# A change to a kernel

A Trainium2 kernel in raw Bass. Each change is traced through the code before it is run; then its result is given, and at the end why.

## The inputs

From the reference program:

~~~python
kernel_name = 'mk_gnn_resnorm_d2_gnn_r32_e9f945'
~~~

The reference program's inputs, by name, type and shape:

~~~text
x: float32 [3125, 128]
src: int32 [100000]
dst: int32 [100000]
edge_attr_16: float32 [100000, 16]
edge_weight: float32 [100000]
node_vec1: float32 [3125, 1]
L0_gnn_w_enc: float32 [128, 128]
L0_gnn_b_enc: float32 [128]
L0_gnn_g_enc: float32 [128]
L0_gnn_be_enc: float32 [128]
L0_gnn_w_time: float32 [32, 1]
L0_gnn_b_time: float32 [32]
L0_gnn_g_time: float32 [32]
L0_gnn_be_time: float32 [32]
L0_gnn_wm: float32 [2, 160, 320]
L0_gnn_bm: float32 [2, 160]
L0_gnn_gm: float32 [2, 160]
L0_gnn_bem: float32 [2, 160]
L0_gnn_wu: float32 [2, 160, 320]
L0_gnn_bu: float32 [2, 160]
L0_gnn_gu: float32 [2, 160]
L0_gnn_beu: float32 [2, 160]
L0_gnn_wg: float32 [2, 1, 160]
L0_gnn_bg: float32 [2, 1]
L0_gnn_w_out: float32 [128, 160]
L0_gnn_b_out: float32 [128]
L1_gnn_Wl: float32 [3, 128, 128]
L1_gnn_bl: float32 [3, 128]
L1_gnn_Wr: float32 [3, 128, 128]
L1_gnn_br: float32 [3, 128]
L1_gnn_We: float32 [3, 16, 128]
L1_gnn_att_w: float32 [3, 4, 32]
L1_gnn_bias: float32 [3, 128]
L1_gnn_gamma: float32 [3, 128]
L1_gnn_beta: float32 [3, 128]
L1_gnn_Wf: float32 [128, 128]
L1_gnn_bf: float32 [128]
~~~

## The kernel

This version passes the check below. Parts that the changes do not touch are left out, as marked.

~~~python
from contextlib import ExitStack
import concourse.bass as bass
from concourse import mybir
F32 = mybir.dt.float32
BF16 = mybir.dt.bfloat16
I32 = mybir.dt.int32
ALU = mybir.AluOpType
ACT = mybir.ActivationFunctionType
AX = mybir.AxisListType
N = 3125
E = 100000
B = 96
NB = 33
NP = B * NB
LASTB = N - (NB - 1) * B
C = 782
LASTC = E - 127 * C
T = 912
NQ = T // 4
ROWS = 128 * T
RW = 19
D = 160
BIG = -float(2 ** 100)
LN_EPS = 1e-5
INPUTS = [
# ... lines 26 to 29 left out
class Queues:
    def __init__(self, new_sem):
        self.new_sem = new_sem
        self.names = ["sync", "gpsimd", "scalar", "tensor", "vector"]
        self.sem = {n: new_sem("s_" + n) for n in self.names}
        self.count = dict.fromkeys(self.names, 0)
        self.todo = {n: [] for n in self.names}
        self.dcount = {}
    def op(self, eng, fn, *waits):
        self.count[eng] += 1
        self.todo[eng].append((fn, waits, self.sem[eng], 1))
        return (self.sem[eng], self.count[eng])
    def dma(self, eng, sem, fn, *waits):
        key = sem.name
        self.dcount[key] = self.dcount.get(key, 0) + 16
        self.todo[eng].append((fn, waits, sem, 16))
        return (sem, self.dcount[key])
    def replay(self, name, eng):
        seen = {}
        for fn, waits, sem, inc in self.todo[name]:
            for w in waits:
                if w is None:
                    continue
                s, v = w
                if seen.get(s.name, 0) < v:
                    eng.wait_ge(s, v)
                    seen[s.name] = v
            fn(eng).then_inc(sem, inc)
def gnn_program(nc, a, out):
    with ExitStack() as ctx:
        def sb(name, shape, dt=F32):
            return ctx.enter_context(nc.sbuf_tensor(name, shape, dt))
        def sem(name):
            return ctx.enter_context(nc.semaphore(name))
        q = Queues(sem)
        V = lambda fn, *w: q.op("vector", fn, *w)
        S = lambda fn, *w: q.op("scalar", fn, *w)
        P = lambda fn, *w: q.op("tensor", fn, *w)
        G = lambda fn, *w: q.op("gpsimd", fn, *w)
        rec_d = nc.dram_tensor("rec_d", (ROWS + 128, RW), F32).ap()
        ste_d = nc.dram_tensor("ste_d", (T // 8, 112, 1024), F32).ap()
        tabs_d = [nc.dram_tensor("ptab_d", (NP, D), F32).ap(), nc.dram_tensor("gtab_d", (NP, 132), F32).ap()]
        SRC = sb("SRC", [128, T], I32)
        DL = sb("DL", [128, T])
        W = sb("W", [128, T])
        PM = sb("PM", [128, T])
        BT = sb("BT", [1, NQ], I32)
        ident = sb("ident", [128, 128])
        identb = sb("identb", [128, 128], BF16)
        iota = sb("iota", [128, B])
        iotab = sb("iotab", [128, B], BF16)
        ones = sb("ones", [128, 128])
        rmask = sb("rmask", [B, 1])
        eps = sb("eps", [128, 1])
        AR = sb("AR", [128, 48840])
        PS = [ctx.enter_context(nc.psum_tensor(f"PS{i}", [128, 512], F32)) for i in range(8)]
        cur = [0]
        def carve(n, parts=128):
            r = AR[0:parts, cur[0]:cur[0] + n]
            cur[0] += n
            assert cur[0] <= 48840, cur[0]
            return r
        X = carve(NB * 128, B).rearrange("p (b f) -> p b f", f=128)
        H = carve(NB * D, B).rearrange("p (b f) -> p b f", f=D)
        Zf = carve(NB * 161, B)
        Z = Zf.rearrange("p (b f) -> p b f", f=161)
# ... lines 96 to 99 left out
        XJ = carve(32 * D)
        STE = carve(4 * 1024, 112).rearrange("p (g n) -> p g n", g=4)
        SQB = carve(4 * 384).rearrange("p (g k n) -> p g k n", g=4, k=4)
# ... lines 103 to 107 left out
        EB = carve(2 * 640).rearrange("p (g n) -> p g n", g=2)
        LB = carve(2 * 644).rearrange("p (g k n) -> p g k n", g=2, k=4)
        VB = carve(3 * 648).rearrange("p (g k n) -> p g k n", g=3, k=4)
        JK = carve(D)
        cur[0] = u0
        RL = carve(2 * 512).rearrange("p (g n) -> p g n", g=2)
        AB = carve(2 * 512).rearrange("p (g n) -> p g n", g=2)
        PX = carve(3 * 528).rearrange("p (g k h c) -> p g k h c", g=3, k=4, h=4)
        MB = carve(2 * 1024, B).bitcast(BF16).rearrange("p (g k h n) -> p g k h n", g=2, k=4, h=4)
        TR = carve(960, B).bitcast(BF16)
        NBB = carve(5 * 192).bitcast(BF16).rearrange("p (g k n) -> p g k n", g=5, k=4)
        AL = carve(6 * 16).rearrange("p (g n) -> p g n", g=6)
        HI = carve(3 * 8).bitcast(BF16).rearrange("p (g n) -> p g n", g=3)
        ARG = carve(3 * 16).rearrange("p (g n) -> p g n", g=3)
        SSQ = carve(4 * 8).rearrange("p (g n) -> p g n", g=4)
        MN = carve(5 * 4, B).rearrange("p (g n) -> p g n", g=5)
        DM = carve(5 * 4, B).rearrange("p (g n) -> p g n", g=5)
        R1 = carve(6 * 4, B).rearrange("p (g n) -> p g n", g=6)
        MT = carve(5 * 4, B).rearrange("p (g n) -> p g n", g=5)
        MALL = carve(34 * 4, B)
# ... lines 128 to 134 left out
        BPQ = carve(2 * D, 1)
        WU1 = carve(2 * 161)
        WU2 = carve(2 * 161, 32)
        BU = carve(161, 1)
        attB = gB[:, 0:128]
        att2B = nbeB[:, 0:128]
        WLx = WPQ1[:, 0:132]
        WEx = WPQ1[:, D:D + 132]
        nv = [carve(64, B) for _ in range(6)]
        end_carve = cur[0]
        one_row = ones[0:1, 0:B]
        c0 = G(lambda e: e.memset(ident[:, :], 0.0))
        c1 = G(lambda e: e.memset(ones[:, :], 1.0))
        c2 = G(lambda e: e.affine_select(out=ident[:, :], in_=ident[:, :], compare_op=ALU.not_equal, fill=1.0,
                                         base=0, pattern=[[-1, 128]], channel_multiplier=1), c0)
        c3 = G(lambda e: e.iota(iota[:, :], [[1, B]], base=0, channel_multiplier=0, allow_small_or_imprecise_dtypes=True))
        t_identb = V(lambda e: e.tensor_copy(identb[:, :], ident[:, :]), c2)
        t_iob = V(lambda e: e.tensor_copy(iotab[:, :], iota[:, :]), c3)
        t_eps = V(lambda e: e.memset(eps[:, :], LN_EPS))
        k = [0]
        def tmp(n, parts=128):
            r = AR[0:parts, k[0]:k[0] + n]
            k[0] += n
            assert k[0] <= 48840
            return r
        EA = tmp(C * 16)
        REC = tmp(C * RW)
# ... lines 162 to 174 left out
        PADT = tmp(57 * RW)
        LT = tmp(128)
        CG = tmp(34)
        CN = tmp(NB)
        NTi = tmp(NB).bitcast(I32)
        NT = tmp(NB)
        TE = tmp(NB)
        OFF = tmp(NB)
        BS = tmp(NB)
        tio = tmp(NQ, 1)
        tb = tmp(NQ, 1)
        RECv = REC.rearrange("p (c w) -> p c w", w=RW)
        s_ld = [sem(f"s_ld{i}") for i in range(4)]
# ... lines 188 to 210 left out
        g6 = G(lambda e: e.affine_select(out=LT, in_=LT, compare_op=ALU.is_gt, fill=0.0, base=0,
                                         pattern=[[1, 128]], channel_multiplier=-1), g6)
        g7 = G(lambda e: e.iota(tio, [[1, NQ]], base=0, channel_multiplier=0, allow_small_or_imprecise_dtypes=True))
        g8 = G(lambda e: e.memset(onesC, 1.0))
        g9 = G(lambda e: e.memset(rmask[:, :], 1.0))
# ... lines 216 to 220 left out
        for b in range(NB + 1):
            v = V(lambda e, b=b: e.tensor_scalar(ga, dstf, float(B * b), 0.0, ALU.is_ge, ALU.add,
                                                 accum_out=CG[:, b:b + 1]), v, v0)
        v = V(lambda e: e.tensor_tensor(CN, CG[:, 0:NB], CG[:, 1:NB + 1], ALU.subtract), v)
        P(lambda e: e.matmul(PS[0][:, 0:NB], LT, CN, start=True, stop=True), v, g6)
        p = P(lambda e: e.matmul(PS[1][:, 0:NB], ones[:, :], CN, start=True, stop=True), c1)
# ... lines 227 to 276 left out
        XO = AR[:, ring0:ring0 + 3 * 448].rearrange("p (g k w) -> p g k w", g=3, k=4)
        SG = STE
# ... lines 279 to 305 left out
        def load(dst, src, *waits):
            loading.append(q.dma("sync", s_w[wi[0]], lambda e: e.dma_start(dst, src), *waits))
        def loaded():
            t = loading[-1]
            loading.clear()
            wi[0] += 1
            return t
        node_sem_next = wi
        def row(v1):
            return v1.unsqueeze(0)
        def bc(v1, n):
            return v1.unsqueeze(0).to_broadcast([n, v1.shape[0]])
        def blocks(dst, src2d, width, *waits):
            load(dst[:, 0:NB - 1, :], src2d[0:(NB - 1) * B, :].rearrange("(b p) f -> p b f", p=B), *waits)
            load(dst[0:LASTB, NB - 1, :], src2d[(NB - 1) * B:N, :], *waits)
        def transpose_block(b, st, src, t_src_, ring1, ring2, two, bank, free):
            r = b % 3
            w = free.get(b - 3)
            p = P(lambda e: e.transpose(PS[bank][:, 0:B], src[:, b, 0:128], ident[0:B, 0:B]), t_src_, st.get("tf%d" % bank), c2)
            if two:
                p = P(lambda e: e.transpose(PS[bank][0:32, 128:128 + B], src[:, b, 128:D], ident[0:B, 0:B]))
            s = S(lambda e: e.activation(ring1[:, r, :], PS[bank][:, 0:B], ACT.Copy), p, w)
            if two:
                s = S(lambda e: e.activation(ring2[:, r, :], PS[bank][0:32, 128:128 + B], ACT.Copy))
            st["tf%d" % bank] = s
            return s
        def sumsq_norm(z3, width, sq, st, ssq, scale, *waits):
            v = V(lambda e: e.tensor_tensor(sq, z3, z3, ALU.mult), *waits)
            v = V(lambda e: e.tensor_reduce(ssq, sq, AX.X, ALU.add), v)
            s = S(lambda e: e.activation(ssq, ssq, ACT.Sqrt, bias=eps[0:B, :], scale=scale), v, t_eps)
            return V(lambda e: e.reciprocal(ssq, ssq), s)
        def mean_free(w3, d, width, *waits):
            v = V(lambda e: e.tensor_reduce(d, w3, AX.X, ALU.add), *waits)
            v = V(lambda e: e.tensor_scalar(d, d, 1.0 / width, None, ALU.mult), v)
            return V(lambda e: e.tensor_tensor(w3, w3, d.unsqueeze(2).to_broadcast(list(w3.shape)), ALU.subtract), v)
# ... lines 341 to 344 left out
        SQ = tab_flat[0:B, 0:NB * D].rearrange("p (b f) -> p b f", f=D)
        SQ128 = tab_flat[0:B, 0:NB * 128].rearrange("p (b f) -> p b f", f=128)
        TABQ = tab_flat.rearrange("p (b f) -> p b f", f=D)
# ... lines 348 to 355 left out
        WE = WU1[:, 0:128]
        BE = BU[:, 0:128]
        WT = WU2[0:2, 0:32]
# ... lines 359 to 366 left out
        ld = loaded()
# ... lines 368 to 392 left out
        XJ2 = XJ[:, 0:32 * 132].rearrange("p (g f) -> p g f", f=132)
        vw_ones = V(lambda e: e.memset(AR[:, z0:z0 + 1], 0.0), v_h)
        ENG = {"vector": mybir.EngineType.DVE, "tensor": mybir.EngineType.PE}
        def block_of(cache, name, j):
            g8 = j // 4
            if cache.get("g") != g8 and cache.get("h") != g8:
                cache["h"], cache["vh"] = cache.get("g"), cache.get("v")
                _, vs = nc.values_load_multi_w_load_instructions(
                    BT[0:1, g8 * 4:g8 * 4 + 4], engines=[ENG[name]], min_val=0, max_val=NB,
                    skip_runtime_bounds_check_because="a sum of NB comparisons, so 0 to NB")
                cache["g"], cache["v"] = g8, vs
            return (cache["v"] if cache["g"] == g8 else cache["vh"])[j % 4]
        edge_end = None
        for l in range(2):
# ... lines 407 to 457 left out
            cp, cv = {}, {}
            def need_ste(t, last_use, used):
                g8 = t // 8
                if g8 not in used:
                    used[g8] = q.dma("sync", s_ste[g8 % 4], lambda e: e.dma_start(STE[:, g8 % 4, :], ste_d[g8]),
                                     last_use.get(g8 - 4), *(ste_w[-4:] if g8 == 0 else []), td)
                return used[g8]
# ... lines 465 to 508 left out
                    def add(e, i=i):
                        o = ACC1[:, bass.ds(block_of(cv, "vector", i), 1), :]
                        return e.tensor_tensor(o, o, PS[4 + i % 3][0:B, 0:162].unsqueeze(1), ALU.add)
# ... lines 512 to 519 left out
            M = Z[:, :, 0:D]
# ... lines 521 to 527 left out
            U = acc_flat[:, 0:NB * 161].rearrange("p (b f) -> p b f", f=161)
# ... lines 529 to 556 left out
        BO = BPQ[:, 0:128]
# ... lines 558 to 560 left out
        ld = loaded()
        st = {}
        fr = {}
        fv = {}
        Z128 = Zf[:, 0:NB * 128].rearrange("p (b f) -> p b f", f=128)
        for b in range(NB):
            s = transpose_block(b, st, H, v_h, HT1, HT2, True, b % 2, fr)
            bk = 2 + b % 2
            o = PS[bk][0:B, 0:128]
            P(lambda e, b=b, o=o: e.matmul(o, HT1[:, b % 3, :], WO1, start=True, stop=False), s, ld, fv.get(b - 2))
            P(lambda e, b=b, o=o: e.matmul(o, HT2[:, b % 3, :], WO2, start=False, stop=False))
            fr[b] = P(lambda e, b=b, o=o: e.matmul(o, one_row, BO, start=False, stop=True))
            fv[b] = V(lambda e, b=b, o=o: e.tensor_copy(Z128[:, b, :], o), fr[b], v_h)
        bc33 = lambda v2: v2.unsqueeze(2).to_broadcast([B, NB, 128])
        bcF = lambda v2: v2.unsqueeze(1).to_broadcast([B, NB, 128])
        v = V(lambda e: e.tensor_tensor(SQ128, Z128, Z128, ALU.mult), fv[NB - 1])
        v = V(lambda e: e.tensor_reduce(n33, SQ128, AX.X, ALU.add), v)
        s = S(lambda e: e.activation(n33, n33, ACT.Sqrt), v)
        v = V(lambda e: e.tensor_scalar(n33, n33, 1e-12, None, ALU.max), s)
        v = V(lambda e: e.reciprocal(n33, n33), v)
        v = V(lambda e: e.tensor_tensor(Z128, Z128, bc33(n33), ALU.mult), v)
        def residual_norm(v):
            v = V(lambda e: e.tensor_tensor(X, X, Z128, ALU.add), v)
            v = V(lambda e: e.tensor_reduce(n33, X, AX.X, ALU.add), v)
            v = V(lambda e: e.tensor_scalar(n33, n33, 1.0 / 128, None, ALU.mult), v)
            v = V(lambda e: e.tensor_tensor(X, X, bc33(n33), ALU.subtract), v)
            r = sumsq_norm(X, 128, SQ128, {}, ssq33, 1.0 / 128, v)
            return V(lambda e: e.tensor_tensor(X, X, bc33(ssq33), ALU.mult), r)
        v_x = residual_norm(v)
        H2 = AR[0:B, NB * 128:NB * 128 + NB * 128].rearrange("p (b f) -> p b f", f=128)
        TABG = tab_flat[0:112, 0:34 * 132].rearrange("p (b f) -> p b f", f=132)
        Z132 = Zf[:, 0:NB * 132].rearrange("p (b f) -> p b f", f=132)
        ACC2 = acc_flat[:, 0:34 * 132].rearrange("p (b h c) -> p b h c", b=34, h=4)
        MALLv = MALL.rearrange("p (b h) -> p b h", h=4)
        WL = WPQ1[:, 0:128]
        BL = BPQ[:, 0:132]
        BR = BU[:, 0:132]
# ... lines 598 to 601 left out
        for l in range(3):
# ... lines 603 to 608 left out
            load(betB, bc(a["beta"][l], B))
            load(biB, bc(a["bias"][l], B))
            load(WEx[B:112, 0:128], a["We"][l], v_h, edge_end)
            ld = loaded()
            v = V(lambda e: e.tensor_scalar(att2B, attB, 0.2, None, ALU.mult), ld)
            v_a = V(lambda e: e.tensor_scalar(attB, attB, 0.8, None, ALU.mult), v)
            for w, lo, hi in ((WLx, 0, 128), (WRx, 0, 128), (BL, 0, 1), (BR, 0, 1), (WEx, B, 112)):
                w = w if lo else w[lo:hi, :]
                w = w[lo:hi, :] if lo else w
                v = V(lambda e, w=w, lo=lo, hi=hi: e.tensor_tensor(RL[lo:hi, 0, 0:128], w[:, 0:128], att2B[lo:hi, :], ALU.mult), v)
                v = V(lambda e, w=w, lo=lo, hi=hi: e.tensor_reduce(w[:, 128:132], RL[lo:hi, 0, 0:128].rearrange("p (h c) -> p h c", h=4), AX.X, ALU.add), v)
            v_t = V(lambda e: e.tensor_copy(TABG[B:112, :, :], WEx[B:112, :].unsqueeze(1).to_broadcast([16, 34, 132])), v, edge_end)
            ld = v_t
            V(lambda e: e.memset(TABG[0:B, NB, :], 0.0), v_h)
            V(lambda e: e.memset(acc_flat, 0.0))
            v_i = V(lambda e: e.memset(MALL, BIG))
            st = {}
            fr = {}
            fa = {}
            fv = {}
            for b in range(NB):
                s = transpose_block(b, st, hsrc, v_h, HT1, HT2, False, b % 2, fr)
                bk = 2 + b % 2
                bk2 = 4 + b % 2
                P(lambda e, b=b, bk=bk: e.matmul(PS[bk][0:B, 0:132], HT1[:, b % 3, :], WLx, start=True, stop=False), s, ld, fa.get(b - 2), v_h)
                P(lambda e, b=b, bk=bk: e.matmul(PS[bk][0:B, 0:132], one_row, BL, start=False, stop=True))
                P(lambda e, b=b, bk=bk2: e.matmul(PS[bk][0:B, 0:132], HT1[:, b % 3, :], WRx, start=True, stop=False), fv.get(b - 2))
                fr[b] = P(lambda e, b=b, bk=bk2: e.matmul(PS[bk][0:B, 0:132], one_row, BR, start=False, stop=True))
                fa[b] = S(lambda e, b=b, bk=bk: e.activation(Z132[:, b, :], PS[bk][0:B, 0:132], ACT.Copy), fr[b], v_h)
                fv[b] = V(lambda e, b=b, bk=bk2: e.tensor_copy(TABG[0:B, b, :], PS[bk][0:B, 0:132]), fr[b], edge_end)
            td = q.dma("sync", s_tab, lambda e: e.dma_start(tabs_d[1].rearrange("(b p) f -> p b f", p=B), Z132), fa[NB - 1], edge_end)
            gat, at, rt, alt, mut, lint, nbt, hit, mxp, mbt, trt, mnt, r1t, gp, argt, pt, pxt, sct, scs, act_ = ({} for _ in range(20))
            ste_t, ste_last, cp, cv, cs = {}, {}, {}, {}, {}
            bound = {}
            for j in range(NQ + 5):
                if j < NQ:
                    for t in range(4 * j, 4 * j + 4):
                        need_ste(min(t + 8, T - 1), ste_last, ste_t) if t else need_ste(0, ste_last, ste_t)
                        gat[t] = q.dma("gpsimd", s_g[t % 32], lambda e, t=t: e.indirect_dma_start(
                            out=XJ2[:, t % 32, :], out_offset=None, in_=tabs_d[1][:, :],
                            in_offset=bass.IndirectOffsetOnAxis(ap=SRC[:, t:t + 1], axis=0)),
                            td, pxt.get(j - 8))
                    for t in range(4 * j, 4 * j + 4):
                        o = PS[(t // 2) % 3][:, (t % 2) * 132:(t % 2 + 1) * 132]
                        P(lambda e, t=t, o=o, j=j: e.matmul(
                            o, STE[:, (t // 8) % 4, (t % 8) * 128:(t % 8 + 1) * 128],
                            TABG[:, bass.ds(block_of(cp, "tensor", j), 1), :], start=True, stop=False, skip_group_check=True),
                            need_ste(t, ste_last, ste_t), lint.get(t // 2 - 3), rt.get(t // 2 - 3), fv[NB - 1], ld)
                        at[t // 2] = P(lambda e, t=t, o=o: e.matmul(o, ident[:, :], XJ2[:, t % 32, :], start=False, stop=True, skip_group_check=True), gat[t])
                        if t % 2:
                            u = t // 2
                            rt[u] = S(lambda e, u=u, j=j: e.activation(
                                RL[:, j % 2, (u % 2) * 256:(u % 2) * 256 + 256].rearrange("p (k f) -> p k f", k=2),
                                PS[u % 3][:, 0:264].rearrange("p (k f) -> p k f", k=2)[:, :, 0:128], ACT.Relu), at[u], mut.get(j - 2), v_t)
                if 3 <= j <= NQ + 2:
                    i = j - 3
                    argt[i] = V(lambda e, i=i: e.tensor_tensor(ARG[:, i % 3, :], AL[:, i % 6, :], PS[5][:, 0:16], ALU.subtract), gp[i], pt.get(i - 3))
                    pt[i] = S(lambda e, i=i: e.activation(PX[:, i % 3, :, :, 32], ARG[:, i % 3, :].rearrange("p (k h) -> p k h", k=4), ACT.Exp), argt[i], scs.get(i - 3))
                if 2 <= j <= NQ + 1:
                    i = j - 2
                    m_ = MB[:, i % 2, :, :, :]
                    t1 = TR[:, 0:1024].rearrange("p (k h n) -> p k h n", k=2, h=4)
                    t2 = TR[:, 1024:1536].rearrange("p (h n) -> p h n", h=4)
                    t3 = TR[:, 1536:1792].rearrange("p (h n) -> p h n", h=4)
                    t4 = TR[:, 1792:1920].rearrange("p (h n) -> p h n", h=4)
                    v = trt[i] = V(lambda e, m_=m_: e.tensor_tensor(t1, m_[:, 0:2, :, :], m_[:, 2:4, :, :], ALU.max), mbt[i], mnt.get(i - 1))
                    v = V(lambda e: e.tensor_tensor(t2, t1[:, 0, :, :], t1[:, 1, :, :], ALU.max), v)
                    v = V(lambda e: e.tensor_tensor(t3, t2[:, :, 0:64], t2[:, :, 64:128], ALU.max), v)
                    v = V(lambda e: e.tensor_tensor(t4, t3[:, :, 0:32], t3[:, :, 32:64], ALU.max), v)
                    v = V(lambda e, i=i: e.tensor_reduce(MT[:, i % 5, :], t4, AX.X, ALU.max), v)
                    def mrow(e, i=i):
                        return MALLv[:, bass.ds(block_of(cv, "vector", i), 1), :]
                    mn = MN[:, i % 5, :].unsqueeze(1)
                    v = V(lambda e, i=i, mn=mn, mrow=mrow: e.tensor_tensor(mn, mrow(e), MT[:, i % 5, :].unsqueeze(1), ALU.max), v, v_i, gp.get(i - 5))
                    v = V(lambda e, i=i, mn=mn, mrow=mrow: e.tensor_tensor(DM[:, i % 5, :].unsqueeze(1), mrow(e), mn, ALU.subtract), v, r1t.get(i - 5))
                    mnt[i] = V(lambda e, mn=mn, mrow=mrow: e.tensor_copy(mrow(e), mn), v)
                    r1t[i] = S(lambda e, i=i: e.activation(R1[:, i % 6, :], DM[:, i % 5, :], ACT.Exp), mnt[i], act_.get(i - 6))
                    for kk in range(4):
                        t = 4 * i + kk
                        p = gp[i] = P(lambda e, i=i, kk=kk, t=t: e.matmul(
                            PS[5][:, kk * 4:kk * 4 + 4], STE[0:B, (t // 8) % 4, (t % 8) * 128:(t % 8 + 1) * 128],
                            MN[:, i % 5, :], start=True, stop=True, skip_group_check=True), mnt[i], argt.get(i - 1))
                        ste_last[t // 8] = p
                if 5 <= j:
                    i = j - 5
                    def scale(e, i=i):
                        o = ACC2[:, bass.ds(block_of(cs, "vector", i), 1), :, :]
                        return e.tensor_tensor(o, o, R1[:, i % 6, :].unsqueeze(1).unsqueeze(3).to_broadcast([B, 1, 4, 33]), ALU.mult)
                    def add(e, i=i):
                        o = ACC2[:, bass.ds(block_of(cs, "vector", i), 1), :, :]
                        return e.tensor_tensor(o, o, PS[6 + i % 2][0:B, 0:132].rearrange("p (a h c) -> p a h c", a=1, h=4), ALU.add)
                    v = V(scale, r1t[i], act_.get(i - 1))
                    act_[i] = V(add, v, scs[i])
                if 4 <= j <= NQ + 3:
                    i = j - 4
                    for kk in range(4):
                        scs[i] = P(lambda e, i=i, kk=kk: e.matmul(
                            PS[6 + i % 2][0:B, 0:132], SQB[:, i % 4, kk, :], PX[:, i % 3, kk, :, :].rearrange("p h c -> p (h c)"),
                            start=(kk == 0), stop=(kk == 3)), pxt[i], sct[i], act_.get(i - 2))
                if 1 <= j <= NQ:
                    i = j - 1
                    for kk in range(4):
                        t = 4 * i + kk
                        bk = 3 + t % 2
                        P(lambda e, i=i, kk=kk, bk=bk: e.matmul(
                            PS[bk][0:B, :].rearrange("p (h n) -> p h n", h=4), NBB[:, i % 5, kk, :],
                            identb[:, :].unsqueeze(1).to_broadcast([128, 4, 128]), start=True, stop=False, skip_group_check=True),
                            nbt[i], bound.get(t - 2), t_identb)
                        for h in range(4):
                            mxp[t] = P(lambda e, i=i, kk=kk, h=h, bk=bk: e.matmul(
                                PS[bk][0:B, h * 128:(h + 1) * 128], HI[:, i % 3, kk * 4 + h:kk * 4 + h + 1].to_broadcast([128, B]),
                                identb[:, :], start=False, stop=(h == 3), skip_group_check=True), hit[i])
                        mbt[i] = bound[t] = S(lambda e, i=i, kk=kk, bk=bk: e.activation(
                            MB[:, i % 2, kk, :, :].rearrange("p h n -> p (h n)"), PS[bk][0:B, :], ACT.Copy), mxp[t], trt.get(i - 2))
                if j < NQ:
                    for kk in range(4):
                        nbt[j] = V(lambda e, j=j, kk=kk: e.tensor_scalar(
                            NBB[:, j % 5, kk, :], iotab[:, :], DL[:, 4 * j + kk:4 * j + kk + 1], BIG, ALU.not_equal, ALU.mult),
                            mxp.get(4 * (j - 5) + 3), sct.get(j - 5), t_iob)
                    mut[j] = V(lambda e, j=j: e.tensor_tensor(
                        AB[:, j % 2, :].rearrange("p (k f) -> p k f", k=4), RL[:, j % 2, :].rearrange("p (k f) -> p k f", k=4),
                        attB.unsqueeze(1).to_broadcast([128, 4, 128]), ALU.mult), rt[2 * j], rt[2 * j + 1], v_a)
                    v = V(lambda e, j=j: e.tensor_reduce(AL[:, j % 6, :], AB[:, j % 2, :].rearrange("p (k f) -> p k f", f=32), AX.X, ALU.add), mut[j])
                    for u in (2 * j, 2 * j + 1):
                        al = AL[:, j % 6, (u % 2) * 8:(u % 2) * 8 + 8].rearrange("p (k h) -> p k h", k=2)
                        v1 = lint[u] = V(lambda e, u=u, al=al: e.tensor_tensor(
                            al, al, PS[u % 3][:, 0:264].rearrange("p (k f) -> p k f", k=2)[:, :, 128:132], ALU.add), v)
                    al = AL[:, j % 6, :].rearrange("p (k h) -> p k h", k=4)
                    alt[j] = V(lambda e, j=j, al=al: e.tensor_tensor(
                        al, al, PM[:, 4 * j:4 * j + 4].unsqueeze(2).to_broadcast([128, 4, 4]), ALU.add), v1)
                    hit[j] = V(lambda e, j=j: e.tensor_copy(HI[:, j % 3, :], AL[:, j % 6, :]), alt[j])
                if 3 <= j <= NQ + 2:
                    i = j - 3
                    sct[i] = S(lambda e, i=i: e.activation(
                        SQB[:, i % 4, :, :].rearrange("p k n -> p (k n)"), NBB[:, i % 5, :, :].rearrange("p k n -> p (k n)"),
                        ACT.Identity, bias=ones[:, 0:1], scale=-1.0 / BIG), nbt[i], scs.get(i - 4))
                    x0_ = (4 * i) % 32
                    pxt[i] = V(lambda e, i=i, x0_=x0_: e.tensor_tensor(
                        PX[:, i % 3, :, :, 0:32], XJ2[:, x0_:x0_ + 4, 0:128].rearrange("p k (h c) -> p k h c", h=4),
                        PX[:, i % 3, :, :, 32:33].to_broadcast([128, 4, 4, 32]), ALU.mult), pt[i])
            edge_end = act_[NQ - 1]
            O = H2
            A2 = ACC2[:, 0:NB, :, :]
            den = Zf[:, NB * 128:NB * 132].rearrange("p (b h) -> p b h", h=4)
            v = V(lambda e: e.tensor_scalar(den, A2[:, :, :, 32], 1e-16, None, ALU.add), edge_end, td)
            v = V(lambda e: e.reciprocal(den, den), v)
            Ov = O.rearrange("p b (h c) -> p b h c", h=4)
            for h in range(4):
                vv = V(lambda e, h=h: e.tensor_tensor(Ov[:, :, h, :], A2[:, :, h, 0:32], den[:, :, h:h + 1].to_broadcast([B, NB, 32]), ALU.mult), v, v_h)
            v = V(lambda e: e.tensor_tensor(O, O, bcF(biB), ALU.add), vv)
            v = V(lambda e: e.tensor_scalar(O[:, NB - 1, :], O[:, NB - 1, :], rmask[:, :], None, ALU.mult), v, g9)
            sm = RL[0:B, 0, 0:128]
            v = V(lambda e: e.tensor_reduce(sm, O.rearrange("p b f -> p f b"), AX.X, ALU.add), v)
            p = P(lambda e: e.matmul(PS[0][0:B, 0:128], ones[0:B, 0:B], sm, start=True, stop=True), v)
            v = V(lambda e: e.tensor_scalar(RL[0:B, 1, 0:128], PS[0][0:B, 0:128], 1.0 / N, None, ALU.mult), p)
            v = V(lambda e: e.tensor_tensor(O, O, bcF(RL[0:B, 1, 0:128]), ALU.subtract), v)
            v = V(lambda e: e.tensor_scalar(O[:, NB - 1, :], O[:, NB - 1, :], rmask[:, :], None, ALU.mult), v)
            v = V(lambda e: e.tensor_tensor(SQ128, O, O, ALU.mult), v)
            v = V(lambda e: e.tensor_reduce(sm, SQ128.rearrange("p b f -> p f b"), AX.X, ALU.add), v)
            p = P(lambda e: e.matmul(PS[0][0:B, 0:128], ones[0:B, 0:B], sm, start=True, stop=True), v)
            s = S(lambda e: e.activation(sm, PS[0][0:B, 0:128], ACT.Sqrt, bias=eps[0:B, :], scale=1.0 / N), p)
            v = V(lambda e: e.reciprocal(sm, sm), s)
            v = V(lambda e: e.tensor_tensor(sm, sm, gamB, ALU.mult), v)
            v = V(lambda e: e.tensor_tensor(O, O, bcF(sm), ALU.mult), v)
            v = V(lambda e: e.tensor_tensor(O, O, bcF(betB), ALU.add), v)
            v_h = V(lambda e: e.scalar_tensor_tensor(O, O, 0.02, O, ALU.mult, ALU.max), v)
            hsrc = H2
        load(WL, a["Wf"], v_h)
        load(BL[:, 0:128], row(a["bf"]))
        ld = loaded()
        st = {}
        fr = {}
        fv = {}
        for b in range(NB):
            s = transpose_block(b, st, hsrc, v_h, HT1, HT2, False, b % 2, fr)
            bk = 2 + b % 2
            o = PS[bk][0:B, 0:128]
            P(lambda e, b=b, o=o: e.matmul(o, HT1[:, b % 3, :], WL, start=True, stop=False), s, ld, fv.get(b - 2))
            fr[b] = P(lambda e, b=b, o=o: e.matmul(o, one_row, BL[:, 0:128], start=False, stop=True))
            fv[b] = V(lambda e, b=b, o=o: e.tensor_copy(Z128[:, b, :], o), fr[b], v_h)
        v = residual_norm(fv[NB - 1])
        s_o = sem("s_o")
        q.dma("sync", s_o, lambda e: e.dma_start(out[0:(NB - 1) * B, :].rearrange("(b p) f -> p b f", p=B), X[:, 0:NB - 1, :]), v)
# ... lines 792 to 794 left out
        def _(e):
            q.replay("gpsimd", e)
        @block.scalar
        def _(e):
            q.replay("scalar", e)
        @block.tensor
        def _(e):
            q.replay("tensor", e)
        @block.vector
        def _(e):
            q.replay("vector", e)
        @block.sync
        def _(e):
            q.replay("sync", e)
            e.wait_ge(s_o, fin[1])
def arrange(inputs):
# ... lines 811 to 814 left out
    h = lambda n: i["L1_gnn_" + n]
    return {
        "x": c(i["x"]), "src": c(i["src"]), "dst": c(i["dst"]), "ea": c(i["edge_attr_16"]), "ew": c(i["edge_weight"]),
        "tvec": c(i["node_vec1"].reshape(-1)), "w_encT": c(g("w_enc").T), "b_enc": c(g("b_enc")), "g_enc": c(g("g_enc")),
# ... lines 819 to 822 left out
        "Wl": c(h("Wl")), "bl": c(h("bl")), "Wr": c(h("Wr")), "br": c(h("br")), "We": c(h("We")),
        "att": c(h("att_w").reshape(3, -1)), "bias": c(h("bias")), "gamma": c(h("gamma")), "beta": c(h("beta")),
        "Wf": c(h("Wf")), "bf": c(h("bf")),
    }
def kernel(**inputs):
# ... lines 828 to 833 left out
    for name, arr in arrange(inputs).items():
        arrays[f"in_{name}"] = arr
        aps[name] = nc.dram_tensor(f"in_{name}", arr.shape, _mybir.dt.from_np(arr.dtype), kind="ExternalInput").ap()
    o = nc.dram_tensor("out_0", (N, 128), F32, kind="ExternalOutput").ap()
# ... lines 838 to 841 left out
~~~

## The check

Each version is built for the chip and then run in the instruction-level simulator with its race detector on. The run must end, and the outputs must be finite and agree with the reference within bounds. A version can fail by a data race, a semaphore race, a deadlock, NaN or inf, wrong values, a read of memory that it has not written, or a refusal by the build. The simulator fills memory that was never written with NaN and refuses most reads of bytes that still belong to an earlier tile.

## Change 1, to the kernel above

~~~diff
--- before.py
+++ after.py
@@ -115,8 +115,8 @@
         PX = carve(3 * 528).rearrange("p (g k h c) -> p g k h c", g=3, k=4, h=4)
         MB = carve(2 * 1024, B).bitcast(BF16).rearrange("p (g k h n) -> p g k h n", g=2, k=4, h=4)
         TR = carve(960, B).bitcast(BF16)
-        NBB = carve(5 * 192).bitcast(BF16).rearrange("p (g k n) -> p g k n", g=5, k=4)
-        AL = carve(6 * 16).rearrange("p (g n) -> p g n", g=6)
+        NBB = carve(7 * 192).bitcast(BF16).rearrange("p (g k n) -> p g k n", g=7, k=4)
+        AL = carve(7 * 16).rearrange("p (g n) -> p g n", g=7)
         HI = carve(3 * 8).bitcast(BF16).rearrange("p (g n) -> p g n", g=3)
         ARG = carve(3 * 16).rearrange("p (g n) -> p g n", g=3)
         SSQ = carve(4 * 8).rearrange("p (g n) -> p g n", g=4)
@@ -140,8 +140,9 @@
         att2B = nbeB[:, 0:128]
         WLx = WPQ1[:, 0:132]
         WEx = WPQ1[:, D:D + 132]
-        nv = [carve(64, B) for _ in range(6)]
+        nv = [carve(34, B) for _ in range(4)]
         end_carve = cur[0]
+        print('END',end_carve)
         one_row = ones[0:1, 0:B]
         c0 = G(lambda e: e.memset(ident[:, :], 0.0))
         c1 = G(lambda e: e.memset(ones[:, :], 1.0))
@@ -639,8 +640,7 @@
             td = q.dma("sync", s_tab, lambda e: e.dma_start(tabs_d[1].rearrange("(b p) f -> p b f", p=B), Z132), fa[NB - 1], edge_end)
             gat, at, rt, alt, mut, lint, nbt, hit, mxp, mbt, trt, mnt, r1t, gp, argt, pt, pxt, sct, scs, act_ = ({} for _ in range(20))
             ste_t, ste_last, cp, cv, cs = {}, {}, {}, {}, {}
-            bound = {}
-            for j in range(NQ + 5):
+            for j in range(NQ + 7):
                 if j < NQ:
                     for t in range(4 * j, 4 * j + 4):
                         need_ste(min(t + 8, T - 1), ste_last, ste_t) if t else need_ste(0, ste_last, ste_t)
@@ -648,104 +648,139 @@
                             out=XJ2[:, t % 32, :], out_offset=None, in_=tabs_d[1][:, :],
                             in_offset=bass.IndirectOffsetOnAxis(ap=SRC[:, t:t + 1], axis=0)),
                             td, pxt.get(j - 8))
-                    for t in range(4 * j, 4 * j + 4):
-                        o = PS[(t // 2) % 3][:, (t % 2) * 132:(t % 2 + 1) * 132]
-                        P(lambda e, t=t, o=o, j=j: e.matmul(
+                def pair(u):
+                    for t in (2 * u, 2 * u + 1):
+                        o = PS[u % 3][:, (t % 2) * 132:(t % 2 + 1) * 132]
+                        P(lambda e, t=t, o=o: e.matmul(
                             o, STE[:, (t // 8) % 4, (t % 8) * 128:(t % 8 + 1) * 128],
-                            TABG[:, bass.ds(block_of(cp, "tensor", j), 1), :], start=True, stop=False, skip_group_check=True),
-                            need_ste(t, ste_last, ste_t), lint.get(t // 2 - 3), rt.get(t // 2 - 3), fv[NB - 1], ld)
-                        at[t // 2] = P(lambda e, t=t, o=o: e.matmul(o, ident[:, :], XJ2[:, t % 32, :], start=False, stop=True, skip_group_check=True), gat[t])
-                        if t % 2:
-                            u = t // 2
-                            rt[u] = S(lambda e, u=u, j=j: e.activation(
-                                RL[:, j % 2, (u % 2) * 256:(u % 2) * 256 + 256].rearrange("p (k f) -> p k f", k=2),
-                                PS[u % 3][:, 0:264].rearrange("p (k f) -> p k f", k=2)[:, :, 0:128], ACT.Relu), at[u], mut.get(j - 2), v_t)
-                if 3 <= j <= NQ + 2:
-                    i = j - 3
-                    argt[i] = V(lambda e, i=i: e.tensor_tensor(ARG[:, i % 3, :], AL[:, i % 6, :], PS[5][:, 0:16], ALU.subtract), gp[i], pt.get(i - 3))
+                            TABG[:, bass.ds(block_of(cp, "tensor", t // 4), 1), :], start=True, stop=False, skip_group_check=True),
+                            need_ste(t, ste_last, ste_t), lint.get(u - 3), rt.get(u - 3), fv[NB - 1], ld)
+                        at[u] = P(lambda e, t=t, o=o: e.matmul(o, ident[:, :], XJ2[:, t % 32, :], start=False, stop=True, skip_group_check=True), gat[t])
+                    rt[u] = S(lambda e: e.activation(
+                        RL[:, (u // 2) % 2, (u % 2) * 256:(u % 2) * 256 + 256].rearrange("p (k f) -> p k f", k=2),
+                        PS[u % 3][:, 0:264].rearrange("p (k f) -> p k f", k=2)[:, :, 0:128], ACT.Relu), at[u], mut.get(u // 2 - 2), v_t)
+                def spread(t):
+                    i, kk, bk = t // 4, t % 4, 3 + t % 2
+                    P(lambda e: e.matmul(
+                        PS[bk][0:B, :].rearrange("p (h n) -> p h n", h=4), NBB[:, i % 7, kk, :],
+                        identb[:, :].unsqueeze(1).to_broadcast([128, 4, 128]), start=True, stop=False, skip_group_check=True),
+                        nbt[i], mbt.get(t - 2), t_identb)
+                    for h in range(4):
+                        mxp[t] = P(lambda e, h=h: e.matmul(
+                            PS[bk][0:B, h * 128:(h + 1) * 128], HI[:, i % 3, kk * 4 + h:kk * 4 + h + 1].to_broadcast([128, B]),
+                            identb[:, :], start=False, stop=(h == 3), skip_group_check=True), hit[i])
+                    mbt[t] = S(lambda e: e.activation(
+                        MB[:, i % 2, kk, :, :].rearrange("p h n -> p (h n)"), PS[bk][0:B, :], ACT.Copy), mxp[t], trt.get(i - 2))
+                if 5 <= j <= NQ + 4:
+                    i = j - 5
+                    argt[i] = V(lambda e, i=i: e.tensor_tensor(
+                        ARG[:, i % 3, :], AL[:, i % 7, :], PS[5][:, (i % 2) * 16:(i % 2) * 16 + 16], ALU.subtract), gp[i], pt.get(i - 3))
+                if 4 <= j <= NQ + 3:
+                    i = j - 4
+                    r1t[i] = S(lambda e, i=i: e.activation(R1[:, i % 6, :], DM[:, i % 5, :], ACT.Exp), mnt[i], act_.get(i - 6))
+                mx = 2 <= j <= NQ + 1
+                if mx:
+                    spread(4 * j - 8)
+                    spread(4 * j - 7)
+                if 5 <= j <= NQ + 4:
+                    i = j - 5
                     pt[i] = S(lambda e, i=i: e.activation(PX[:, i % 3, :, :, 32], ARG[:, i % 3, :].rearrange("p (k h) -> p k h", k=4), ACT.Exp), argt[i], scs.get(i - 3))
-                if 2 <= j <= NQ + 1:
-                    i = j - 2
-                    m_ = MB[:, i % 2, :, :, :]
-                    t1 = TR[:, 0:1024].rearrange("p (k h n) -> p k h n", k=2, h=4)
-                    t2 = TR[:, 1024:1536].rearrange("p (h n) -> p h n", h=4)
-                    t3 = TR[:, 1536:1792].rearrange("p (h n) -> p h n", h=4)
-                    t4 = TR[:, 1792:1920].rearrange("p (h n) -> p h n", h=4)
-                    v = trt[i] = V(lambda e, m_=m_: e.tensor_tensor(t1, m_[:, 0:2, :, :], m_[:, 2:4, :, :], ALU.max), mbt[i], mnt.get(i - 1))
-                    v = V(lambda e: e.tensor_tensor(t2, t1[:, 0, :, :], t1[:, 1, :, :], ALU.max), v)
-                    v = V(lambda e: e.tensor_tensor(t3, t2[:, :, 0:64], t2[:, :, 64:128], ALU.max), v)
-                    v = V(lambda e: e.tensor_tensor(t4, t3[:, :, 0:32], t3[:, :, 32:64], ALU.max), v)
-                    v = V(lambda e, i=i: e.tensor_reduce(MT[:, i % 5, :], t4, AX.X, ALU.max), v)
-                    def mrow(e, i=i):
-                        return MALLv[:, bass.ds(block_of(cv, "vector", i), 1), :]
-                    mn = MN[:, i % 5, :].unsqueeze(1)
-                    v = V(lambda e, i=i, mn=mn, mrow=mrow: e.tensor_tensor(mn, mrow(e), MT[:, i % 5, :].unsqueeze(1), ALU.max), v, v_i, gp.get(i - 5))
-                    v = V(lambda e, i=i, mn=mn, mrow=mrow: e.tensor_tensor(DM[:, i % 5, :].unsqueeze(1), mrow(e), mn, ALU.subtract), v, r1t.get(i - 5))
-                    mnt[i] = V(lambda e, mn=mn, mrow=mrow: e.tensor_copy(mrow(e), mn), v)
-                    r1t[i] = S(lambda e, i=i: e.activation(R1[:, i % 6, :], DM[:, i % 5, :], ACT.Exp), mnt[i], act_.get(i - 6))
+                if j < NQ:
+                    pair(2 * j)
+                if mx:
+                    spread(4 * j - 6)
+                if j < NQ:
+                    pair(2 * j + 1)
+                if mx:
+                    spread(4 * j - 5)
+                if 5 <= j <= NQ + 4:
+                    i = j - 5
+                    sct[i] = S(lambda e, i=i: e.activation(
+                        SQB[:, i % 4, :, :].rearrange("p k n -> p (k n)"), NBB[:, i % 7, :, :].rearrange("p k n -> p (k n)"),
+                        ACT.Identity, bias=ones[:, 0:1], scale=-1.0 / BIG), nbt[i], scs.get(i - 4))
+                if 4 <= j <= NQ + 3:
+                    i = j - 4
                     for kk in range(4):
                         t = 4 * i + kk
-                        p = gp[i] = P(lambda e, i=i, kk=kk, t=t: e.matmul(
-                            PS[5][:, kk * 4:kk * 4 + 4], STE[0:B, (t // 8) % 4, (t % 8) * 128:(t % 8 + 1) * 128],
-                            MN[:, i % 5, :], start=True, stop=True, skip_group_check=True), mnt[i], argt.get(i - 1))
-                        ste_last[t // 8] = p
-                if 5 <= j:
-                    i = j - 5
-                    def scale(e, i=i):
-                        o = ACC2[:, bass.ds(block_of(cs, "vector", i), 1), :, :]
-                        return e.tensor_tensor(o, o, R1[:, i % 6, :].unsqueeze(1).unsqueeze(3).to_broadcast([B, 1, 4, 33]), ALU.mult)
-                    def add(e, i=i):
-                        o = ACC2[:, bass.ds(block_of(cs, "vector", i), 1), :, :]
-                        return e.tensor_tensor(o, o, PS[6 + i % 2][0:B, 0:132].rearrange("p (a h c) -> p a h c", a=1, h=4), ALU.add)
-                    v = V(scale, r1t[i], act_.get(i - 1))
-                    act_[i] = V(add, v, scs[i])
-                if 4 <= j <= NQ + 3:
-                    i = j - 4
+                        gp[i] = P(lambda e, i=i, kk=kk, t=t: e.matmul(
+                            PS[5][:, (i % 2) * 16 + kk * 4:(i % 2) * 16 + kk * 4 + 4], STE[0:B, (t // 8) % 4, (t % 8) * 128:(t % 8 + 1) * 128],
+                            MN[:, i % 5, :], start=True, stop=True, skip_group_check=True), mnt[i], argt.get(i - 2))
+                        ste_last[t // 8] = gp[i]
+                if 6 <= j <= NQ + 5:
+                    i = j - 6
                     for kk in range(4):
                         scs[i] = P(lambda e, i=i, kk=kk: e.matmul(
                             PS[6 + i % 2][0:B, 0:132], SQB[:, i % 4, kk, :], PX[:, i % 3, kk, :, :].rearrange("p h c -> p (h c)"),
                             start=(kk == 0), stop=(kk == 3)), pxt[i], sct[i], act_.get(i - 2))
-                if 1 <= j <= NQ:
-                    i = j - 1
-                    for kk in range(4):
-                        t = 4 * i + kk
-                        bk = 3 + t % 2
-                        P(lambda e, i=i, kk=kk, bk=bk: e.matmul(
-                            PS[bk][0:B, :].rearrange("p (h n) -> p h n", h=4), NBB[:, i % 5, kk, :],
-                            identb[:, :].unsqueeze(1).to_broadcast([128, 4, 128]), start=True, stop=False, skip_group_check=True),
-                            nbt[i], bound.get(t - 2), t_identb)
-                        for h in range(4):
-                            mxp[t] = P(lambda e, i=i, kk=kk, h=h, bk=bk: e.matmul(
-                                PS[bk][0:B, h * 128:(h + 1) * 128], HI[:, i % 3, kk * 4 + h:kk * 4 + h + 1].to_broadcast([128, B]),
-                                identb[:, :], start=False, stop=(h == 3), skip_group_check=True), hit[i])
-                        mbt[i] = bound[t] = S(lambda e, i=i, kk=kk, bk=bk: e.activation(
-                            MB[:, i % 2, kk, :, :].rearrange("p h n -> p (h n)"), PS[bk][0:B, :], ACT.Copy), mxp[t], trt.get(i - 2))
+                def mask(kk):
+                    if j < NQ:
+                        nbt[j] = V(lambda e, j=j: e.tensor_scalar(
+                            NBB[:, j % 7, kk, :], iotab[:, :], DL[:, 4 * j + kk:4 * j + kk + 1], BIG, ALU.not_equal, ALU.mult),
+                            mxp.get(4 * (j - 7) + 3), sct.get(j - 7), t_iob)
+                tree = 3 <= j <= NQ + 2
+                i = j - 3
+                m_ = MB[:, i % 2, :, :, :]
+                t1 = TR[:, 0:1024].rearrange("p (k h n) -> p k h n", k=2, h=4)
+                t2 = TR[:, 1024:1536].rearrange("p (h n) -> p h n", h=4)
+                t3 = TR[:, 1536:1792].rearrange("p (h n) -> p h n", h=4)
+                t4 = TR[:, 1792:1920].rearrange("p (h n) -> p h n", h=4)
+                mn = MN[:, i % 5, :].unsqueeze(1)
+                def mrow(e, i=i):
+                    return MALLv[:, bass.ds(block_of(cv, "vector", i), 1), :]
+                if tree:
+                    v = trt[i] = V(lambda e, m_=m_: e.tensor_tensor(t1, m_[:, 0:2, :, :], m_[:, 2:4, :, :], ALU.max), mbt[4 * i + 3], mnt.get(i - 1))
+                mask(0)
+                if tree:
+                    v = V(lambda e: e.tensor_tensor(t2, t1[:, 0, :, :], t1[:, 1, :, :], ALU.max), v)
+                mask(1)
+                if tree:
+                    v = V(lambda e: e.tensor_tensor(t3, t2[:, :, 0:64], t2[:, :, 64:128], ALU.max), v)
+                mask(2)
+                if tree:
+                    v = V(lambda e: e.tensor_tensor(t4, t3[:, :, 0:32], t3[:, :, 32:64], ALU.max), v)
+                mask(3)
                 if j < NQ:
-                    for kk in range(4):
-                        nbt[j] = V(lambda e, j=j, kk=kk: e.tensor_scalar(
-                            NBB[:, j % 5, kk, :], iotab[:, :], DL[:, 4 * j + kk:4 * j + kk + 1], BIG, ALU.not_equal, ALU.mult),
-                            mxp.get(4 * (j - 5) + 3), sct.get(j - 5), t_iob)
                     mut[j] = V(lambda e, j=j: e.tensor_tensor(
                         AB[:, j % 2, :].rearrange("p (k f) -> p k f", k=4), RL[:, j % 2, :].rearrange("p (k f) -> p k f", k=4),
                         attB.unsqueeze(1).to_broadcast([128, 4, 128]), ALU.mult), rt[2 * j], rt[2 * j + 1], v_a)
-                    v = V(lambda e, j=j: e.tensor_reduce(AL[:, j % 6, :], AB[:, j % 2, :].rearrange("p (k f) -> p k f", f=32), AX.X, ALU.add), mut[j])
+                if tree:
+                    v = V(lambda e, i=i: e.tensor_reduce(MT[:, i % 5, :], t4, AX.X, ALU.max), v)
+                if j < NQ:
+                    va = V(lambda e, j=j: e.tensor_reduce(AL[:, j % 7, :], AB[:, j % 2, :].rearrange("p (k f) -> p k f", f=32), AX.X, ALU.add), mut[j])
+                if tree:
+                    v = V(lambda e, i=i, mn=mn, mrow=mrow: e.tensor_tensor(mn, mrow(e), MT[:, i % 5, :].unsqueeze(1), ALU.max), v, v_i, gp.get(i - 5))
+                if 7 <= j:
+                    i7 = j - 7
+                    def scale(e, i=i7):
+                        o = ACC2[:, bass.ds(block_of(cs, "vector", i), 1), :, :]
+                        return e.tensor_tensor(o, o, R1[:, i % 6, :].unsqueeze(1).unsqueeze(3).to_broadcast([B, 1, 4, 33]), ALU.mult)
+                    def add(e, i=i7):
+                        o = ACC2[:, bass.ds(block_of(cs, "vector", i), 1), :, :]
+                        return e.tensor_tensor(o, o, PS[6 + i % 2][0:B, 0:132].rearrange("p (a h c) -> p a h c", a=1, h=4), ALU.add)
+                    vs = V(scale, r1t[i7], act_.get(i7 - 1))
+                if tree:
+                    v = V(lambda e, i=i, mn=mn, mrow=mrow: e.tensor_tensor(DM[:, i % 5, :].unsqueeze(1), mrow(e), mn, ALU.subtract), v, r1t.get(i - 5))
+                if j < NQ:
                     for u in (2 * j, 2 * j + 1):
-                        al = AL[:, j % 6, (u % 2) * 8:(u % 2) * 8 + 8].rearrange("p (k h) -> p k h", k=2)
-                        v1 = lint[u] = V(lambda e, u=u, al=al: e.tensor_tensor(
-                            al, al, PS[u % 3][:, 0:264].rearrange("p (k f) -> p k f", k=2)[:, :, 128:132], ALU.add), v)
-                    al = AL[:, j % 6, :].rearrange("p (k h) -> p k h", k=4)
+                        al = AL[:, j % 7, (u % 2) * 8:(u % 2) * 8 + 8].rearrange("p (k h) -> p k h", k=2)
+                        va2 = lint[u] = V(lambda e, u=u, al=al: e.tensor_tensor(
+                            al, al, PS[u % 3][:, 0:264].rearrange("p (k f) -> p k f", k=2)[:, :, 128:132], ALU.add), va)
+                if tree:
+                    mnt[i] = V(lambda e, mn=mn, mrow=mrow: e.tensor_copy(mrow(e), mn), v)
+                if j < NQ:
+                    al = AL[:, j % 7, :].rearrange("p (k h) -> p k h", k=4)
                     alt[j] = V(lambda e, j=j, al=al: e.tensor_tensor(
-                        al, al, PM[:, 4 * j:4 * j + 4].unsqueeze(2).to_broadcast([128, 4, 4]), ALU.add), v1)
-                    hit[j] = V(lambda e, j=j: e.tensor_copy(HI[:, j % 3, :], AL[:, j % 6, :]), alt[j])
-                if 3 <= j <= NQ + 2:
-                    i = j - 3
-                    sct[i] = S(lambda e, i=i: e.activation(
-                        SQB[:, i % 4, :, :].rearrange("p k n -> p (k n)"), NBB[:, i % 5, :, :].rearrange("p k n -> p (k n)"),
-                        ACT.Identity, bias=ones[:, 0:1], scale=-1.0 / BIG), nbt[i], scs.get(i - 4))
+                        al, al, PM[:, 4 * j:4 * j + 4].unsqueeze(2).to_broadcast([128, 4, 4]), ALU.add), va2)
+                if 5 <= j <= NQ + 4:
+                    i = j - 5
                     x0_ = (4 * i) % 32
                     pxt[i] = V(lambda e, i=i, x0_=x0_: e.tensor_tensor(
                         PX[:, i % 3, :, :, 0:32], XJ2[:, x0_:x0_ + 4, 0:128].rearrange("p k (h c) -> p k h c", h=4),
                         PX[:, i % 3, :, :, 32:33].to_broadcast([128, 4, 4, 32]), ALU.mult), pt[i])
+                if j < NQ:
+                    hit[j] = V(lambda e, j=j: e.tensor_copy(HI[:, j % 3, :], AL[:, j % 7, :]), alt[j], mxp.get(4 * (j - 3) + 3))
+                if 7 <= j:
+                    act_[i7] = V(add, vs, scs[i7])
             edge_end = act_[NQ - 1]
             O = H2
             A2 = ACC2[:, 0:NB, :, :]
~~~

### Trace

1. Hunks in order.
- Carves: `NBB` goes from 5 to 7 slots (+384 words) and `AL` from 6 to 7 slots (+16 words).
- `nv` goes from 6×64 to 4×34 words (−248), and a `print` is added.
- `bound` is removed; the loop runs to `NQ + 7`.
- Loop body: `pair(u)` and `spread(t)` become functions and are interleaved. Stages for group i: `pair`, `nbt`, `mut`, `lint`, `hit` at j=i; `spread` at i+2 (PS3, PS4); tree and `mnt` at i+3; `r1t`, `gp` at i+4; `argt`, `pt`, `sct`, `pxt` at i+5; `scs` at i+6; `scale`, `add` at i+7.
- `gp[i]` now writes `PS[5]` columns `(i % 2) * 16` onward and waits `argt.get(i - 2)` instead of `argt.get(i - 1)`. `argt[i]` reads the same half.
- `mbt` is keyed by t. `hit` gains a wait on `mxp`.

2. Space. The net growth is 384+16−248 = 152 words, 608 bytes. The total against `assert cur[0] <= 48840` cannot be formed, since lines 96–99, 103–107 and 128–134 are left out. The users of `nv` are also left out; `n33` and `ssq33` hold NB = 33 columns, which fits 34.

3. Order on trip j. Tensor: spread(4j−8), spread(4j−7), pair(2j), spread(4j−6), pair(2j+1), spread(4j−5), gp[j−4], scs[j−6].
Scalar: r1t[j−4], mbt[4j−8], mbt[4j−7], pt[j−5], rt[2j], mbt[4j−6], rt[2j+1], mbt[4j−5], sct[j−5].
Vector: argt[j−5], tree of j−3 mixed with masks, mut[j], the tree's reduce into `MT`, `va`, mn, scale, DM, lint[2j], lint[2j+1], mnt[j−3], alt, pxt[j−5], hit[j], act_[j−7].
`op` hands out a token when it is queued, so every wait names an instruction queued earlier. No cycle among the printed waits can form. The direct lookups all exist: `gp[i]` at j=i+5 was made at i+4, `mbt[4 * i + 3]` at i+3 was made at i+2, `scs[i7]` a trip earlier, and `act_[227]` is made at j=234, the last trip of `range(235)`.

4. `PS[5]`, the bytes. `gp[i]` overwrites half i%2, last read by `argt[i-2]`, which it waits on. `argt[i]` waits `gp[i]`, the last of four matmuls; the Trainium skill, TensorE: Matmul & The Clock Gate, states that matmuls complete in program order. Each has `start=True, stop=True`, so cleared written-bits lose no sum. The byte-level hazards are covered.

5. `PS[5]`, the bank. Both halves, columns 0:16 and 16:32, lie in one 2 KiB bank, and both accesses cover all 128 partitions (`STE[0:B, ..., 128 columns]` gives 128 output partitions; `argt` reads `PS[5][:, ...]`). Can `argt[j-5]` on vector run together with `gp[j-4]` on tensor?
- j=4: `gp[0]` writes 0:16; nothing reads yet.
- j=5: `argt[0]` reads 0:16, waiting `gp[0]`. `gp[1]` writes 16:32, waiting `mnt[1]` and `argt.get(-1)` = None. `mnt[1]` was queued on trip 4, before `argt[0]`.
- j=100: `argt[95]` reads 16:32; `gp[96]` writes 0:16 after `mnt[96]` (trip 99) and `argt[94]` (trip 99).
- j=231: `argt[226]` and `gp[227]`, the same shape.
The old wait `argt.get(i - 1)` was the edge from that read to the next write, and it is gone.

6. Does an earlier tensor wait on trip j cover a vector count at or past `argt[j-5]`? Direct vector waits: `nbt[j-2]`, `hit[j-2]`, `lint[2j-3]` and `lint[2j-2]` (both trip j−1), `mnt[j-4]`. All were queued before `argt[j-5]`. Through scalar: spread(4j−6) waits `mbt[4j-8]`, which stands before `pt[j-5]` in the scalar queue. spread(4j−5) waits `mbt[4j-7]`, also before `pt[j-5]`, because `pt` is queued after both first spreads. `pair(2j+1)` waits `rt[2j-2]`, trip j−1. Through gpsimd: `gat[t]` waits `pxt.get(j - 8)`, trip j−3. `mbt[4j-8]` itself waits `trt[j-4]`, trip j−1. The first scalar token past `pt[j-5]` that tensor waits on is `sct[j-5]` or `mbt[4j-6]`, both on trip j+1. `scs[j-6]` waits `pxt[j-6]` of trip j−1 and comes after `gp` anyway. So no chain leads from `argt[j-5]` to `gp[j-4]`, and `argt[j-5]` waits only for `gp[j-5]`. The two are unordered in both directions on trips 5 to 231. The Trainium skill, PSUM — Partial Sum Buffer, states that two engines on one bank and quadrant collide even at disjoint columns, and that guarding goes by bank and quadrant, not address. This is a bank conflict, first on layer 0, trip 5.

7. Other banks. PS0–2: `pair(u)` waits `lint[u-3]` and `rt[u-3]`. `lint[u]` waits `va`, which follows `mut[j]`, which waited both `rt`; scalar and vector reads are apart. PS3/4: `spread(t)` waits `mbt.get(t - 2)`, and `mbt[t]` waits `mxp[t]`. PS6/7: `scs[i]` at i+6 waits `act_[i-2]`, queued at i+5.

8. SBUF rings.
- `MB` slot i%2: `mbt` at trip i+2 waits `trt[i-2]`, made at i+1. Closed.
- `NBB` %7: written at j after `sct[j-7]` (trip j−2) and `mxp` of group j−7.
- `HI` %3: `hit[j]` waits `mxp[4(j-3)+3]`, trip j−1.
- `AL` %7: `va` at j overwrites the slot read by `argt[j-7]` on trip j−2; vector waits on its own later counts (`mut[j]`) in between.
- `R1` %6: `r1t[i]` at i+4 waits `act_[i-6]`, queued at i+1.
- `XJ2`: 32 slots is 8 groups; `pxt[j-8]` exists from trip j−3.
- `PX` %3: `pt[i]` at i+5 waits `scs[i-3]`, trip i+3; `pxt[i]` follows `pt[i]`.
- `MN`, `DM` %5: waits `gp[i-5]` and `r1t[i-5]`, both queued a trip earlier.

9. `STE` ring. Group g8 is first requested at t = 8·g8−8, trip j = 2·g8−2, and waits `last_use.get(g8 - 4)`. Slot g8−4 holds groups i = 2·g8−8 and 2·g8−7; the later `gp` is queued at trip 2·g8−3. For g8=4: requested at j=6, `gp[1]` queued at j=5. The entry is the final reader, with one trip of margin.

10. Closures and register caches. `pair`, `spread` and `mask` take u, t, kk as arguments, so their lambdas bind per call; `mask` binds `j=j`. `cv` serves group j−3 and `cs` group j−7 separately, each advancing by one group. `act_[i7]` uses `add` with `i=i7` bound.

11. Weighing. The one fault found on the printed lines is the unordered pair on `PS[5]`: vector read `argt[i]` against tensor write `gp[i+1]`, missing an edge on every schedule. The values stay right in a byte model, so a detector that tracked bytes only would let it through; the check counts bank conflicts as races. A space assert or a missing `nv` entry would come earlier, at build, but no printed line shows one. The forecast is a PSUM bank conflict reported at about trip 5 of the first attention layer.

Verdict before the run: it fails with a data race (chance of passing: 22 in 100).

### Result

The version failed with a data race.

~~~text
PsumBankConflict: PSUM bank conflict (core 0): PE WRITE(PS5) and the earlier DVE READ(PS5) both use PSUM bank 5, partitions 0-31, and nothing orders them: the earlier instruction is DVE instruction #6092 and engine PE is only synchronized with DVE instructions through #6089.
Prior Instruction I-109595 : DVE TensorTensor wait:S[s_tensor]>=7876 out=[dt.float32@AR_set+45789:[[48840, 128], [1, 16]]] in=[dt.float32@AR_set+45653:[[48840, 128], [1, 16]], dt.float32@PS5_set:[[512, 128], [1, 16]]] op=AluOpType.subtract  update:S[s_vector]++1
Current Instruction I-55490 :  PE Matmult wait:S[s_vector]>=6089 out=[dt.float32@PS5_set+16:[[512, 128], [1, 4]]] in=[dt.float32@AR_set+45873:[[48840, 96], [1, 4]], dt.float32@AR_set+31397:[[48840, 96], [1, 128]]] start_tensor_calc=True stop_tensor_calc=True tile_size=(128, 128) tile_position=(0, 0)  update:S[s_tensor]++1
~~~

## Trying a fix

Steps 5 and 6 found it. The DVE read #6092 of `PS5` columns 0:16 is `argt[0]`; the PE write at `PS5_set+16` is `gp[1]`. Its wait `S[s_vector]>=6089` is `mnt[1]`, three DVE instructions earlier. `gp[i]` must again wait for `argt[i-1]`.

~~~diff
--- before.py
+++ after.py
@@ -705,5 +705,5 @@
                         gp[i] = P(lambda e, i=i, kk=kk, t=t: e.matmul(
                             PS[5][:, (i % 2) * 16 + kk * 4:(i % 2) * 16 + kk * 4 + 4], STE[0:B, (t // 8) % 4, (t % 8) * 128:(t % 8 + 1) * 128],
-                            MN[:, i % 5, :], start=True, stop=True, skip_group_check=True), mnt[i], argt.get(i - 2))
+                            MN[:, i % 5, :], start=True, stop=True, skip_group_check=True), mnt[i], argt.get(i - 1))
                         ste_last[t // 8] = gp[i]
                 if 6 <= j <= NQ + 5:
~~~

On trip j `argt[j-5]` is queued before `gp[j-4]` and waits only for `gp[j-5]` and `pt[j-8]`, so the restored edge closes no cycle. With `argt[i]` waiting for `gp[i]`, accesses to bank 5 alternate. The later vector count also covers `argt[i-2]`. No semaphore count or space total changes. The other printed banks and rings appear guarded; the remaining risk is a second fault on a left-out line or after trip 5. Chance of passing: 89 in 100.

The patched version passed the check.

The pass bears out the missing edge; the patched version was not run on a chip. The patch cures the fault: each later `gp` now follows the previous `argt` read of the bank. It gives up the overlap of `gp[i]` with `argt[i-1]`. The two column halves stay, but they no longer let the writer run ahead of the reader. The loop already uses all eight banks, `PS[0]` to `PS[7]`, so no free bank is left for the second half.

## Why change 1 failed

The deciding rule is in the message and in the Trainium skill, PSUM — Partial Sum Buffer: two engines must be kept apart per bank and quadrant, even at disjoint columns. Before the change, `argt.get(i - 1)` protected these lines.

On a chip, an overlap in time would raise `PSUM_COLLISION` with status 1004 and can give the reader wrong data, per the same page (not run).

The trace in hindsight. Steps 5 and 6 decided it.

Step 6: "`lint[2j-3]` and `lint[2j-2]` (both trip j−1)" is false; `lint[2j-3]` is queued on trip j−2. Step 8: `gp[i-5]` and `r1t[i-5]` "both queued a trip earlier" is false; both are queued on trip i−1 and waited on at trip i+3, four trips later. Step 6 also says that `argt[j-5]` "waits only for `gp[j-5]`"; from trip 8 on it also waits for `pt[j-8]`, which does not follow `gp[j-4]`. None of these errors changes a finding.

Step 2 rested on left-out lines for space and for `nv`. The patched version built and passed, which settles both doubts. The result also shows that the detector tracks banks, as step 11 expected.

To carry over. When a change splits a PSUM tensor by columns and loosens a wait between two engines, check whether the parts share a bank and quadrant. If they do, every two accesses to it from different engines must still be ordered, for example by a direct wait or through a chain of waits.
